# A change to a kernel

A Trainium2 kernel in raw Bass. Each change is traced through the code before it is run; then its result is given, and at the end why.

## The inputs

From the reference program:

~~~python
kernel_name = 'mk_decoder_preln_d2_seqx_r8_6d664f'
~~~

The reference program's inputs, by name, type and shape:

~~~text
x: float32 [2, 512, 128]
ctx_768: float32 [2, 77, 96]
L0_attn_cons_vec: float32 [16]
L0_attn_Wq: float32 [128, 128]
L0_attn_bq: float32 [128]
L0_attn_Wk: float32 [128, 128]
L0_attn_bk: float32 [128]
L0_attn_Wv: float32 [128, 128]
L0_attn_bv: float32 [128]
L0_attn_cg_W: float32 [128, 16]
L0_attn_cg_b: float32 [16]
L0_attn_am_W: float32 [16, 16]
L0_attn_am_b: float32 [16]
L0_attn_ca_Win: float32 [128, 384]
L0_attn_ca_bin: float32 [384]
L0_attn_ca_Wout: float32 [128, 128]
L0_attn_ca_bout: float32 [128]
L0_attn_mc_Win: float32 [128, 384]
L0_attn_mc_bin: float32 [384]
L0_attn_mc_Wout: float32 [128, 128]
L0_attn_mc_bout: float32 [128]
L0_attn_Wo: float32 [128, 128]
L0_attn_bo: float32 [128]
L0_xattn_Wq: float32 [128, 128]
L0_xattn_bq: float32 [128]
L0_xattn_Wk: float32 [96, 128]
L0_xattn_bk: float32 [128]
L0_xattn_Wv: float32 [96, 128]
L0_xattn_bv: float32 [128]
L0_xattn_Wo: float32 [128, 128]
L0_xattn_bo: float32 [128]
L0_ffn_centroids: float32 [8, 128]
L0_ffn_routing_bias: float32 [8]
L0_ffn_Wfc_r: float32 [8, 512, 128]
L0_ffn_Wproj_r: float32 [8, 128, 512]
L0_ffn_Wfc_sh: float32 [2, 512, 128]
L0_ffn_Wproj_sh: float32 [2, 128, 512]
L1_attn_qkv_w: float32 [384, 128]
L1_attn_qkv_b: float32 [384]
L1_attn_proj_w: float32 [128, 128]
L1_attn_proj_b: float32 [128]
L1_xattn_Wq: float32 [128, 128]
L1_xattn_bq: float32 [128]
L1_xattn_Wk: float32 [96, 128]
L1_xattn_bk: float32 [128]
L1_xattn_Wv: float32 [96, 128]
L1_xattn_bv: float32 [128]
L1_xattn_W1: float32 [128, 256]
L1_xattn_b1: float32 [256]
L1_xattn_W2: float32 [256, 128]
L1_xattn_b2: float32 [128]
L1_ffn_Wg: float32 [16, 128]
L1_ffn_W1: float32 [16, 128, 128]
L1_ffn_W2: float32 [16, 64, 128]
L1_ffn_Ws1: float32 [128, 256]
L1_ffn_Ws2: float32 [128, 128]
~~~

## The kernel

This version passes the check below. Parts that the changes do not touch are left out, as marked.

~~~python
from contextlib import ExitStack
import numpy as np
import concourse.bass as bass
from concourse import mybir
F32 = mybir.dt.float32
BF16 = mybir.dt.bfloat16
F32R = mybir.dt.float32r
ALU = mybir.AluOpType
ACT = mybir.ActivationFunctionType
AX = mybir.AxisListType
P = 128
D = 128
NB, S = 2, 512
# ... lines 14 to 17 left out
CTX_PAD = 80
# ... lines 19 to 23 left out
class Sems:
    def __init__(self, nc, ctx):
        self.nc, self.ctx, self.made = nc, ctx, {}
# ... lines 27 to 35 left out
class Chain:
    def __init__(self, eng, sem):
        self.eng, self.sem, self.n = eng, sem, 0
# ... lines 39 to 42 left out
class LayerNorm:
    def __init__(self, K, tag, banks=(0, 1)):
        self.K, self.tag, self.banks = K, tag, banks
        self.stats_done = K.sem(f"{tag}_stats_done")
        self.aggr_done = K.sem(f"{tag}_aggr_done")
        self.std_ready = K.sem(f"{tag}_std_ready")
        self.rstd_ready = K.sem(f"{tag}_rstd_ready")
        self.xn_ready = K.sem(f"{tag}_xn_ready")
        self.turned = K.sem(f"{tag}_turned")
        self.h_ready = K.sem(f"{tag}_h_ready")
        self.h_by_dve = K.sem(f"{tag}_h_by_dve")
    def table(self, act):
        K, nc = self.K, self.K.nc
        nc.scalar.activation(K.warm[:, :], K.eps[:, :], ACT.Sqrt)
    def stats(self, dve, b):
        K, nc = self.K, self.K.nc
# ... lines 59 to 64 left out
        K, nc = self.K, self.K.nc
# ... lines 66 to 73 left out
        K, nc = self.K, self.K.nc
# ... lines 75 to 81 left out
        K, nc = self.K, self.K.nc
# ... lines 83 to 87 left out
        K, nc = self.K, self.K.nc
# ... lines 89 to 95 left out
        K, nc = self.K, self.K.nc
# ... lines 97 to 108 left out
class Job:
    stride = None
    def __init__(self, q, k, v, rows, heads, hd, b, key_tiles, q0, k0, out, scale, width, mparts, after=()):
        self.q, self.k, self.v, self.rows = q, k, v, rows
        self.heads, self.hd, self.b, self.key_tiles, self.q0, self.k0 = heads, hd, b, key_tiles, q0, k0
        self.out, self.scale, self.width, self.mparts = out, scale, width, mparts
        self.after = after
        self.after_v = self.after_b = ()
        self.G = len(heads)
        self.keys = sum(n for _, n in key_tiles)
        self.stride = self.stride or self.keys
        if self.keys > 512 // self.G:
            self.a_blocks = [([qt], [[j], [j + 1]]) for j in range(0, self.G, 2) for qt in range(TPB)]
        else:
            self.a_blocks = [([qt, qt + 1], [list(range(self.G))] * 2) for qt in range(0, TPB, 2)]
        self.units = [(kt, j) for kt in range(len(key_tiles)) for j in range(self.G)]
# ... lines 125 to 133 left out
    def products(self, heads, q0):
        return [(c * self.keys, self.keys, self.q_at(j, q0, P, 0), self.k_at(j, self.k0, self.keys, 0))
                for c, j in enumerate(heads)]
# ... lines 137 to 162 left out
class StripJob(Job):
    def __init__(self, q, k, v, strip, b, out, scale, mparts, first=0, count=4):
        super().__init__(q, k, v, 32, list(range(4 * strip + first, 4 * strip + first + count)), 8, b, KEY_TILES, b * S,
                         b * S, out, scale, 32, mparts)
        self.strip, self.first = strip, first
    def q_at(self, j, t0, n, more):
        row = 32 * (self.first + j)
        return self.q[row:row + 32, self.strip, t0:t0 + n]
    def k_at(self, j, t0, n, more):
        row = 32 * (self.first + j)
        return self.k[row:row + 32, self.strip, t0:t0 + n]
    def max_rows(self, part):
        row = 32 * self.first + 8 * (3 - self.strip) + part
        return self.q[row:row + 32 * (self.G - 1) + 1:32, self.strip, self.q0:self.q0 + S]
class Attention:
    A_SLOTS, B_SLOTS, P_SLOTS = 2, 3, 10
    A_PLACES = (0, 1, 1, 2)
    held_lead = 8
# ... lines 181 to 187 stand in the diff
        self.a_scores_ready = K.sem(f"{tag}_a_scores_ready")
        self.a_max_done = K.sem(f"{tag}_a_max_done")
        self.m_turned = K.sem(f"{tag}_m_turned")
        self.m_first_part = K.sem(f"{tag}_m_first_part")
        self.b_scores_ready = K.sem(f"{tag}_b_scores_ready")
        self.probs_ready = K.sem(f"{tag}_probs_ready")
        self.pv_done = K.sem(f"{tag}_pv_done")
        self.o_evacuated = K.sem(f"{tag}_o_evacuated")
        self.o_turned = K.sem(f"{tag}_o_turned")
        self.sums_inverted = K.sem(f"{tag}_sums_inverted")
        self.misc_read = K.sem(f"{tag}_misc_read")
        self.m_landed = [K.sem(f"{tag}_m_landed{i}") for i in range(lead + 1)]
        self.landed_at = []
        for u, job in enumerate(jobs):
            self.landed_at.append(32 + (self.landed_at[u - lead - 1] if u > lead else 0))
        self.a_at, self.unit_at, self.pv_at = {}, {}, {}
        self.group_end = []
        a = g = v = 0
        for u, job in enumerate(jobs):
            for i in range(len(job.a_blocks)):
                self.a_at[u, i] = a
                a += 1
            for i, (kt, j) in enumerate(job.units):
                self.unit_at[u, i] = g
                g += 1
                if j == job.G - 1:
                    self.group_end.append((g - 1, u, kt))
                    self.pv_at[u, kt] = v
                    v += 1
# ... lines 217 to 222 stand in the diff
            if read:
                before = uses[-self.A_SLOTS] if len(uses) >= self.A_SLOTS else None
                self.free_at[step] = (before, read)
                self.bank_of[step] = self.A_BANK + 2 * (len(uses) % self.A_SLOTS)
                uses.append(read)
    def counted(self, sem):
        self.count[sem.name] = self.count.get(sem.name, 0) + 1
        return sem, self.count[sem.name]
# ... lines 231 to 233 left out
        return self.counted(self.misc_read) if step[0] in "MT" else None
    def _schedule(self, extras, held):
        order, jobs = self.order, self.jobs
        todo, late = list(self.group_end), []
        g = 0
        def flush(upto, jobs_to=len(jobs)):
            for at, step in [x for x in late if x[0] <= upto]:
                order.append(step)
                late.remove((at, step))
            while todo and todo[0][0] <= upto - self.V_LAG and todo[0][1] < jobs_to:
                _, u, kt = todo.pop(0)
                order.append(("V", u, kt))
                if kt == len(jobs[u].key_tiles) - 1:
                    order.append(("E", u, 0))
                    late.append((upto + self.T_LAG, ("T", u, 0)))
        starts = [0, *held, len(jobs)]
        for first, end in zip(starts, starts[1:]):
            if first:
                before = g
                while late or [x for x in todo if x[1] < first]:
                    flush(before, first)
                    before += 1
                order += extras.get(("held", first), [])
            blocks = [(u, i) for u in range(first, end) for i in range(len(jobs[u].a_blocks))]
            units = [(u, i) for u in range(first, end) for i in range(len(jobs[u].units))]
            issued, whole = 0, []
            for n, (u, i) in enumerate(units):
                wanted = min(len(blocks), (self.held_lead if first else self.lead_blocks)
                             + 2 * (n // 4) + self.A_PLACES[n % 4] + min(n // 4, self.lead_growth))
                turn, whole = whole, []
                while issued < wanted:
                    v, at = blocks[issued]
                    order.append(("A", v, at))
                    issued += 1
                    order += [("M", w, 0) for w in turn]
                    turn = []
                    if at == len(jobs[v].a_blocks) - 1:
# ... lines 271 to 274 left out
                order += [("M", w, 0) for w in turn]
                if u in whole:
                    order.append(("M", u, 0))
                    whole = []
                order.append(("B", u, i))
                order += extras.get(g, [])
                flush(g)
                g += 1
        while todo or late:
# ... lines 284 to 289 stand in the diff
        before = self.free_at[step][0]
        if before:
            pe.wait_ge(*before)
    def m_count(self, u):
# ... lines 294 to 299 left out
        pass
    def extra_sync(self, sp, step):
        pass
    def tensor(self, pe):
# ... lines 304 to 309 stand in the diff
            job = self.jobs[u]
            if kind == "A":
                tiles, heads = job.a_blocks[i]
                n = self.a_at[u, i]
                if i == 0:
                    for s, value in job.after:
                        pe.wait_ge(s, value)
                self.slot_free(pe, step)
                for half in range(2):
                    bank = self.bank_of[step] + half
                    q0 = job.q0 + tiles[half % len(tiles)] * P
                    for at, size, rows, keys in job.products(heads[half], q0):
                        last = nc.tensor.matmul(ps[:, bank, at:at + size], rows, keys, start=True, stop=True,
                                                skip_group_check=True)
# ... lines 324 to 331 left out
            elif kind == "B":
                kt, j = job.units[i]
                g = self.unit_at[u, i]
                if i == 0:
                    pe.wait_ge(self.m_landed[u % (self.lead + 1)], self.landed_at[u])
# ... lines 337 to 345 left out
            elif kind == "V":
                start, size = job.key_tiles[i]
                g = [self.unit_at[u, n] for n, (kt, _) in enumerate(job.units) if kt == i]
# ... lines 349 to 354 left out
                for j in range(job.G):
                    slot = g[j] % self.P_SLOTS
                    last = nc.tensor.matmul(
                        ps[job.width * j:job.width * (j + 1), self.O_BANK, :],
                        job.v[0:size, job.b, i, job.heads[j], :], self.probs[0:size, slot, :],
                        start=(i == 0), stop=(i == len(job.key_tiles) - 1), skip_group_check=True)
                last.then_inc(self.pv_done, 1)
            elif kind == "T":
# ... lines 363 to 365 left out
                for qt in range(TPB):
                    last = nc.tensor.transpose(ps[:, self.bank_of[step], qt * rows:(qt + 1) * rows],
                                               self.osb[0:rows, u % 2, qt * P:(qt + 1) * P], K.ident[0:rows, 0:rows])
                last.then_inc(self.o_turned, 1)
    def vector(self, dve):
        nc, ps = self.K.nc, self.K.ps
        turned = 0
        for step in self.order:
            kind, u, i = step
            if kind not in "AMBVET":
                self.extra_vector(dve, step)
                continue
            job = self.jobs[u]
            if kind == "A":
# ... lines 380 to 382 left out
                if i == 0 and u > self.lead:
                    dve.wait_ge(self.m_turned, u - self.lead)
                bank = self.bank_of[step]
                scores = ps[:, bank:bank + 2, 0:len(heads[0]) * job.stride]
# ... lines 387 to 394 left out
            elif kind == "M":
                dve.wait_ge(self.m_first_part, u + 1)
                part = job.mparts[0:job.G, u % (self.lead + 1), :, :]
                first = part[:, 0, :] if part.dtype == BF16 else as_f32(part[:, 0, :])
                nc.vector.tensor_tensor(part[:, 1, :], ps[0:job.G, self.bank_of[step], :], first, ALU.subtract) \
                    .then_inc(self.misc_read, 1)
            elif kind == "E" and self.evacuate_on_vector:
# ... lines 402 to 405 left out
                nc.vector.tensor_copy(self.osb[0:rows, u % 2, :], ps[0:rows, self.O_BANK, :])                     .then_inc(self.o_evacuated, 1)
# ... lines 407 to 421 left out
    def scalar(self, act):
        nc, ps = self.K.nc, self.K.ps
        for step in self.order:
# ... lines 425 to 440 left out
            elif kind == "M":
                slot = u % (self.lead + 1)
                act.wait_ge(self.m_turned, u + 1)
                if u > self.lead:
                    act.wait_ge(self.m_landed[slot], self.landed_at[u - self.lead - 1])
                nc.scalar.copy(job.mparts[0:job.G, slot, 0, :], ps[0:job.G, self.bank_of[step], :]) \
                    .then_inc(self.m_first_part, 1)
            elif kind == "E" and not self.evacuate_on_vector:
# ... lines 449 to 452 left out
                nc.scalar.copy(self.osb[0:rows, u % 2, :], ps[0:rows, self.O_BANK, :]).then_inc(self.o_evacuated, 1)
    def sync(self, sp):
        for step in self.order:
# ... lines 456 to 469 left out
class Stacks:
    def __init__(self, K, tag, items, slots, bufs, bank):
        self.K, self.items, self.slots, self.bank = K, items, slots, bank
        self.full, self.rest, self.parts = bufs
        self.projected = K.sem(f"{tag}_projected")
        self.gate_done = K.sem(f"{tag}_gate_done")
        self.f_by_act = K.sem(f"{tag}_f_by_act")
        self.f_by_dve = K.sem(f"{tag}_f_by_dve")
        self.part1_done = K.sem(f"{tag}_part1_done")
        self.rest_done = K.sem(f"{tag}_rest_done")
        self.part2_done = K.sem(f"{tag}_part2_done")
        self.part3_done = K.sem(f"{tag}_part3_done")
        self.v_done = K.sem(f"{tag}_v_done")
        self.cut = [n for n, it in enumerate(items) if it["kind"] in "qk"]
        self.stacked = [K.sem(f"{tag}_stacked{i}") for i in range(len(self.cut))]
# ... lines 485 to 512 left out
    def pe_project(self, pe, n):
        K, nc, it = self.K, self.K.nc, self.items[n]
        bank = self.bank(n)
# ... lines 516 to 524 left out
        K, nc, it = self.K, self.K.nc, self.items[n]
# ... lines 526 to 551 left out
    def dve_read(self, dve, n):
        K, nc, it = self.K, self.K.nc, self.items[n]
        bank = self.bank(n)
        if it["kind"] == "v":
            dve.wait_ge(self.projected, n + 1)
            for t, (at, size) in enumerate(it["tiles"]):
                last = nc.vector.tensor_tensor(
                    it["dst"](t, size),
                    K.ps[0:size, bank, t * D:(t + 1) * D].rearrange("p (h d) -> p h d", d=it["hd"]),
                    it["bias"][0:size, :].rearrange("p (h d) -> p h d", d=it["hd"]), ALU.add)
            last.then_inc(self.v_done, 1)
        elif it.get("gated"):
# ... lines 564 to 567 left out
            nc.vector.scalar_tensor_tensor(out=self.full[:, self._m(n) % self.slots, 0:cols],
                                           in0=K.ps[:, bank, 0:cols], scalar=it["bias"], in1=K.gate[:, 0:cols],
                                           op0=ALU.add, op1=ALU.mult).then_inc(self.f_by_dve, 1)
    def split(self, eng, ops, first=0, end=None):
        for m, n in list(enumerate(self.cut))[first:end]:
# ... lines 573 to 580 left out
            if it["parts"] == 2:
                ops.tensor_tensor(self._part(n, 1), full, as_f32(self._part(n, 0)), ALU.subtract) \
                    .then_inc(self.rest_done, 1)
                continue
# ... lines 585 to 590 left out
    def loads(self, n):
        it = self.items[n]
        if it.get("step"):
            pairs = PAIRS if it["parts"] == 3 else PASSES
            places = [(pair[it["kind"] == "k"], it["stack"][c::it["step"], :, it["s0"]:it["s0"] + it["cols"]])
                      for c, pair in enumerate(pairs)]
            return sorted(places, key=lambda x: x[0])
        places, row, hd, count = [], 0, it["hd"], it["parts"]
        for size in range(count, 0, -1):
            for part in range(size):
                at = row + hd * (part if it["kind"] == "q" else size - 1 - part)
                places.append((part, it["stack"][at:at + hd, :, it["s0"]:it["s0"] + it["cols"]]))
            row += size * hd
        return sorted(places, key=lambda x: x[0])
    def load(self, eng, n, first=0, end=None):
# ... lines 606 to 608 left out
        m, count = self._m(n), it["parts"]
        if it.get("filled"):
            eng.wait_ge(*it["filled"])
        for part, dst in self.loads(n)[first:end]:
            if part == 0:
                eng.wait_ge(self.part1_done, m + 1)
            elif count == 2:
# ... lines 616 to 619 left out
            eng.dma_start(as_f32(dst) if dst.dtype == F32R else dst, as_f32(src) if count == 2 else src) \
# ... lines 621 to 628 left out
def interleaved(nc, out, w, moving, sides):
    size = P // sides
    for s in range(sides):
        last = nc.tensor.matmul(out[s * size:(s + 1) * size], w[:, s::sides], moving, start=True, stop=True,
                                skip_group_check=True)
# ... lines 634 to 640 left out
def three_passes(nc, out, weights, moving, start, stop):
    for i, (a, b) in enumerate(PASSES):
        last = nc.tensor.matmul(out, weights(a), moving(b), start=(start and i == 0), stop=(stop and i == 2),
                                skip_group_check=True)
    return last
def attention_buffers(sb, tag, where):
    return (sb("probs_" + tag, [P, Attention.P_SLOTS, 512], F32, where), sb("osb_" + tag, [P, 2, 512], F32, where),
            sb("negmax_" + tag, [P, 5, TPB, 4], F32, where))
BF16_ONES = float(np.frombuffer(np.array([0x3F803F80], np.uint32).tobytes(), np.float32)[0])
# ... lines 650 to 655 stand in the diff
            pe.wait_ge(ready, i + 1)
        nc.tensor.transpose(K.ps[:, bank0 + i // TPB, P * (i % TPB):P * (i % TPB) + P], src[:, i, :],
                            K.ident[:, :]).then_inc(sem, 1)
SQUARES = ["L0_attn_Wq", "L0_attn_Wk", "L0_attn_Wv", "L0_attn_cg_W", "L0_attn_ca_Wq", "L0_attn_ca_Wk",
# ... lines 660 to 668 left out
def decoder_kernel(nc, A, out):
    ctx = ExitStack()
    with ctx:
        K = Kernel()
        K.nc = nc
        K.sem = Sems(nc, ctx)
        def sb(name, shape, dt=F32, where=ctx):
            return where.enter_context(nc.sbuf_tensor(name, shape, dt))
        K.ps = ctx.enter_context(nc.psum_tensor("ps", [P, 8, 512], F32))
        K.x_tok = sb("x_tok", [P, NT, D])
        K.h_ft = sb("h_ft", [P, NB * S])
        K.xn = sb("xn", [P, NT, D])
        K.stats = sb("stats", [P, NT, 6])
        K.mv = sb("mv", [P, NT, 2])
        K.std = sb("std", [P, 2, NT])
        K.eps = sb("eps", [P, 1])
        K.warm = sb("warm", [P, 1])
        K.ident = sb("ident", [P, P])
        K.inv = sb("inv", [P, 64])
        K.by_strip = sb("columns_by_strip", [P, len(COLUMNS)])
        K.gate = sb("gate", [P, HALF])
        y_ft = sb("y_ft", [CTX_D, NB * CTX_LEN])
        tok_a = sb("tok_a", [P, NT, D])
        ft_a = sb("ft_a", [P, NB * S])
        W, col, row = {}, {}, {}
        squares_sb = sb("square_weights", [P, len(SQUARES), D])
        context_sb = sb("context_weights", [CTX_D, len(CONTEXT_WEIGHTS), D])
# ... lines 696 to 701 stand in the diff
            W[n] = context_sb[:, i, :]
        for i, n in enumerate(COLUMNS):
            col[n] = columns_sb[:, i:i + 1]
        for i, n in enumerate(ROWS):
# ... lines 706 to 717 left out
        with ExitStack() as st:
            packed = [(squares_sb, "squares"), (columns_sb, "columns"), (rows_sb, "rows"), (modulation, "modulation"),
# ... lines 720 to 731 left out
        X = CrossTiles(K, sb, W, row, y_ft)
# ... lines 733 to 750 left out
class GatedAttention(Attention):
    lead_growth = 4
    def __init__(self, K, stk, stk_prologue, bufs, jobs, lead, prologue, extras, held, W, col, row):
        self.stk, self.stk_prologue, self.W, self.col, self.row = stk, stk_prologue, W, col, row
        self.tok_a, self.tok_b, self.ft_a, self.c_ft = bufs[3:]
        self.mix_read_act = K.sem("mix_read_act")
        self.mix_read_dve = K.sem("mix_read_dve")
        self.mix_ready = K.sem("mix_ready")
# ... lines 759 to 765 stand in the diff
        for s in self.mixes:
            steps += (s[0], s[2]) in (("C", 1), ("D", 1))
            self.step_at[s] = steps
    def read_when(self, step):
        kind, u, i = step
        if kind == "P" and u >= self.stk_prologue:
            return self.stk.read_when(u)
        if kind in "CD":
            return self.counted(self.mix_read_act if i == 0 else self.mix_read_dve)
        return super().read_when(step)
    def read(self, step):
        return self.free_at[step][1]
    def last_turned(self, eng, b, meta):
        u = max(n for n, j in enumerate(self.jobs) if j.b == b and j.meta == meta)
        eng.wait_ge(*self.free_at["T", u, 0][1])
    def extra_tensor(self, pe, step):
        K, nc, ps, bank = self.K, self.K.nc, self.K.ps, self.bank_of.get(step)
        kind, b, i = step
# ... lines 784 to 793 left out
        if kind not in "CD":
# ... lines 795 to 797 left out
        if i == 0 or (kind, i) == ("C", 2):
            self.last_turned(pe, b, kind == "D")
            src = self.tok_b if i == 0 else self.tok_a
            for t in range(TPB):
                last = nc.tensor.transpose(ps[:, bank, t * P:(t + 1) * P], src[:, b * TPB + t, :], K.ident[:, :])
        elif i == 1:
            pe.wait_ge(*self.read((kind, b, 0)))
            w = self.W["L0_attn_ca_Wout" if kind == "C" else "L0_attn_mc_Wout"]
            last = nc.tensor.matmul(ps[:, bank, :], w[:, :], self.ft_a[:, half], start=True, stop=True)
        else:
            pe.wait_ge(self.c_ready, NB + b + 1)
            for t in range(TPB):
                last = nc.tensor.matmul(ps[:, bank, t * P:(t + 1) * P],
                                        self.ft_a[:, b * S + t * P:b * S + (t + 1) * P],
                                        self.W["L0_attn_Wo"][:, :], start=True, stop=True, skip_group_check=True)
        last.then_inc(self.mix_ready, 1)
    def extra_scalar(self, act, step):
        kind, b, i = step
# ... lines 816 to 821 left out
        elif kind in "CD" and i == 0:
# ... lines 823 to 828 left out
        K, nc = self.K, self.K.nc
        kind, b, i = step
# ... lines 831 to 835 left out
        if kind not in "CD" or i == 0:
# ... lines 837 to 866 left out
        kind, n, _ = step
# ... lines 868 to 872 left out
def gated_attention(K, sb, st, A, W, col, row, packed, weights, tok_a, ft_a, w_ident, x_loaded, w_loaded):
# ... lines 874 to 890 left out
    def q_or_k(kind, w, b, stack, hd, parts, h=None, **more):
        weights, bias = W["L0_attn_" + w][:, :], "L0_attn_" + w.replace("W", "b")
        items.append(dict(kind=kind, w=weights, sides=PAIR_SIDES if parts == 3 else 1,
                          bias=(col_at if parts == 3 else col)[bias], h=h or K.h_ft, t0=b * S, cols=S, s0=b * S,
                          stack=stack, hd=hd, parts=parts, **more))
    def v_of(w, b, v, hd, h=None, **more):
        items.append(dict(kind="v", w=W["L0_attn_" + w][:, :], bias=row["L0_attn_" + w.replace("W", "b")],
                          h=h or K.h_ft, cols=S, hd=hd, tiles=[(b * S + t * P, P) for t in range(TPB)],
                          dst=lambda t, size: v[0:size, b, t, :, 0:hd], **more))
# ... lines 900 to 902 left out
        items.append(dict(kind="gate", w=W["L0_attn_cg_W"][:, :], bias=gate_bias[:, :], h=K.h_ft, t0=b * S,
                          cols=S, sides=PAIR_SIDES))
# ... lines 905 to 913 left out
    PROLOGUE = 4
# ... lines 915 to 922 left out
        for g, count in groups:
# ... lines 924 to 933 left out
    jobs = []
    for b in range(NB):
        jobs += jobs_of("gated", b, (7 * b, 7 * b + 2, 7 * b + 3))
        jobs += jobs_of("causal", b, (7 * b + 4, 7 * b + 5, 7 * b + 6))
    for b in range(NB):
        jobs += jobs_of("meta", b, (14 + 3 * b, 15 + 3 * b, 16 + 3 * b))
    def item_steps(first, n, at, extras, gap=2):
        for i in range(n):
            extras.setdefault(2 * (at + gap * i), []).append(("P", first + i, 0))
            extras.setdefault(2 * (at + gap * i + 1), []).append(("Q", first + i, 0))
            extras.setdefault(2 * (at + gap * i + 2), []).append(("R", first + i, 0))
    extras = {}
    item_steps(4, 3, 1, extras)
    item_steps(7, 4, 12, extras)
    item_steps(11, 3, 40, extras)
    for i in range(3):
        extras.setdefault(2 * (46 + i), []).append(("C", 0, i))
    item_steps(14, 3, 50, extras)
    for at, step in ((168, ("C", 1, 0)), (170, ("C", 1, 1)), (172, ("C", 1, 2)), (174, ("P", 17, 0)),
                     (175, ("P", 18, 0))):
        extras.setdefault(at, []).append(step)
    held = 15
    W_AT = (183, 185, 187, 189)
    extras["held", held] = [("Q", 17, 0), ("Q", 18, 0), ("R", 17, 0), ("R", 18, 0), ("P", 19, 0)] + [("D", 0, 0), ("D", 0, 1), ("D", 0, 2)]
    extras["end"] = [("D", 1, 0), ("D", 1, 1), ("D", 1, 2)]
    prologue = [("P", n, 0) for n in range(PROLOGUE)]
    for a in range(WeightQuant.COUNT):
        extras.setdefault(W_AT[a], []).append(("W", a, 0))
    prologue += [(kind, n, 0) for kind in "QL" for n in range(PROLOGUE)]
    bufs = (*attention_buffers(sb, "0", st), tok_a, tok_b, ft_a, c_ft)
    att = GatedAttention(K, stk, PROLOGUE, bufs, jobs, 2, prologue, extras, (held,), W, col, row)
    ln = LayerNorm(K, "ln0")
    x_second = K.sem("x_second")
    gate_ready, gate_sum = K.sem("gate_ready"), K.sem("gate_sum")
    late_loaded = K.sem("late_loaded")
    att.weights = weights
    att.ln = ln
    att.late_loaded = (late_loaded, 16 * (len(packed) - 3))
    squares = packed[0][0]
# ... lines 973 to 975 left out
    with nc.Block() as block:
        @block.sync
        def _(sp):
            sp.dma_start(K.x_tok[:, 0:TPB, :], x_tiles[:, 0:TPB, :]).then_inc(x_loaded, 16)
            sp.dma_start(squares[:, 0:FIRST_SQUARES, :], A["squares"][:, 0:FIRST_SQUARES, :]).then_inc(w_loaded, 16)
# ... lines 981 to 983 left out
            sp.dma_start(squares[:, FIRST_SQUARES:, :], A["squares"][:, FIRST_SQUARES:, :]).then_inc(late_loaded, 16)
# ... lines 985 to 987 left out
            att.sync(sp)
        @block.scalar
        def _(act):
# ... lines 991 to 997 left out
            act.wait_ge(gate_sum, 3)
            att.scalar(act)
# ... lines 1000 to 1016 left out
        def _(pe):
            pe.wait_ge(w_ident, 3)
            pe.wait_ge(w_loaded, 16 * 4)
            interleaved(nc, K.ps[:, 7, 0:1], W["L0_attn_am_W"], W["L0_attn_cons_vec"][:, :], PAIR_SIDES) \
                .then_inc(gate_ready, 1)
            for at, sides in ((32, PAIR_SIDES), (64, STRIP_SIDES)):
                interleaved(nc, K.ps[:, 7, at:at + len(COLUMNS)], K.ident, packed[1][0][:, :], sides) \
                    .then_inc(gate_ready, 1)
            ln.tensor(pe)
            ln.wait_half(pe, 0)
            att.tensor(pe)
        @block.vector
        def _(dve):
            fill_stack(nc.vector, q16[:, :, :], 0).then_inc(made_q, 1)
            for b in range(NB):
                dve.wait_ge((x_loaded, x_second)[b], 16)
                ln.stats(dve, b)
            for b in range(NB):
                ln.normalise(dve, b)
            dve.wait_ge(gate_ready, 3)
            summed = Chain(dve, gate_sum)
# ... lines 1038 to 1044 left out
            att.weight_chain = Chain(dve, K.sem("weights_quantised"))
            att.vector(dve)
def attention_block(nc, att):
    with nc.Block() as block:
        @block.sync
        def _(sp):
            att.sync(sp)
        @block.scalar
        def _(act):
            att.scalar(act)
        @block.tensor
        def _(pe):
            att.tensor(pe)
        @block.vector
        def _(dve):
            att.vector(dve)
# ... lines 1061 to 1071 left out
def cross_attention_wide(K, sb, st, W, col, row, A, y_ft, tok_a, ft_a, late, ffn0_loaded, rest_loaded):
    nc = K.nc
    wfc, wproj, w1, w2, ws1, ws2, xw1, xw2 = late
    NK = CTX_LEN
# ... lines 1076 to 1086 left out
    with nc.Block() as block:
# ... lines 1088 to 1098 left out
        def _(pe):
            nc.tensor.matmul(K.ps[:, 7, 0:NB * NK], W["L0_xattn_Wk"][:, :], y_ft[:, :], start=True,
                             stop=True).then_inc(n["kv_done"], 1)
            for b in range(NB):
                nc.tensor.matmul(K.ps[0:NK, 6, b * D:(b + 1) * D], y_ft[:, b * NK:(b + 1) * NK],
                                 W["L0_xattn_Wv"][:, :], start=True, stop=True,
                                 skip_group_check=True).then_inc(n["kv_done"], 1)
# ... lines 1106 to 1111 left out
            for i in range(NT):
                if i % TPB == 0:
                    pe.wait_ge(n["q_out"], i // TPB + 1)
                nc.tensor.matmul(K.ps[:, 4 + i // TPB, (i % TPB) * NK:(i % TPB + 1) * NK], qx[:, i * P:(i + 1) * P],
                                 kx[:, (i // TPB) * NK:(i // TPB + 1) * NK], start=True, stop=True,
                                 skip_group_check=True).then_inc(n["s_done"], 1)
# ... lines 1118 to 1126 left out
            for i in range(NT):
                if i % TPB == 0:
                    pe.wait_ge(n["o_out"], i // TPB + 1)
                nc.tensor.matmul(K.ps[:, 4 + i // TPB, P * (i % TPB):P * (i % TPB) + P],
                                 ft_a[:, i * P:(i + 1) * P], W["L0_xattn_Wo"][:, :], start=True, stop=True,
                                 skip_group_check=True).then_inc(n["y_done"], 1)
# ... lines 1133 to 1199 left out
class QuantTiles:
    BANK = (2, 4, 6)
    def __init__(self, K, sb):
        self.v = sb("v_q", [P, NB, TPB, 16, 32])
        self.wT = sb("wqT", [P, 4, D])
        self.bias = sb("qkv_bias", [1, 3, D])
        self.ones_row = sb("ones_row", [1, 512])
        self.ones = sb("ones_rows", [6, P])
        self.round = sb("plus_round", [P, 1])
        self.ends = sb("x_ends", [P, 2, NB])
        self.strip = sb("strip_rows", [P, 2, 4, 4])
        self.picked = sb("strip_picked", [P, 2, 4])
        self.bounds = sb("strip_bounds", [P, 2, 2, 4])
        self.ident = sb("ident_bf16", [P, P], BF16)
# ... lines 1214 to 1246 left out
class CrossTiles:
    def __init__(self, K, sb, W, row, y_ft):
        keys = NB * CTX_LEN
        self.K, self.W, self.row, self.y_ft = K, W, row, y_ft
        self.q = sb("qs_x", [P, 4, NB * S], F32R)
        self.k = sb("ks_x", [P, 4, 4, NB * CTX_PAD], F32R)
        self.v = sb("v_x", [P, NB, 1, 16, 32])
        self.full = sb("full_kx", [P, keys])
        self.parts = sb("parts_kx", [P, 2, keys], F32R)
        self.n = {x: K.sem("kx_" + x) for x in ("made", "projected", "full", "first", "second", "v_out", "stacked")}
# ... lines 1257 to 1268 left out
    def project(self, pe, bank):
        K, nc, keys = self.K, self.K.nc, NB * CTX_LEN
        interleaved(nc, K.ps[:, bank, 0:keys], self.W["L1_xattn_Wk"], self.y_ft[:, :], STRIP_SIDES) \
            .then_inc(self.n["projected"], 1)
        for b in range(NB):
            nc.tensor.matmul(K.ps[0:CTX_LEN, bank, 256 + b * D:256 + (b + 1) * D],
                             self.y_ft[:, b * CTX_LEN:(b + 1) * CTX_LEN], self.W["L1_xattn_Wv"][:, :], start=True,
                             stop=True, skip_group_check=True).then_inc(self.n["projected"], 1)
    def first_parts(self, act, bank):
        K, nc = self.K, self.K.nc
# ... lines 1279 to 1281 left out
        nc.scalar.activation(self.parts[:, HIGH, :], product, ACT.Identity, bias=bias).then_inc(self.n["first"], 1)
    def split(self, pool):
        pool.wait_ge(self.n["full"], 1)
        pool.wait_ge(self.n["first"], 1)
        self.K.nc.gpsimd.tensor_tensor(self.parts[:, LOW, :], self.full[:, :], as_f32(self.parts[:, HIGH, :]),
                                       ALU.subtract).then_inc(self.n["second"], 1)
    def values(self, dve, bank):
        K, nc = self.K, self.K.nc
        dve.wait_ge(self.n["made"], self.MADE)
        dve.wait_ge(self.n["first"], 1)
# ... lines 1292 to 1296 left out
    def load(self, sp):
        n, loads = self.n, 0
        sp.wait_ge(n["made"], 5)
        for c, (_, part) in enumerate(PASSES):
            sp.wait_ge(n[("first", "second")[part]], 1)
# ... lines 1302 to 1308 left out
def experts_gelu(K, sb, st, W, routing_b, wfc, wproj, ffn0_loaded, nc, Q, X, weights, columns_sb):
    E, NS, FT = 8, 2, 4
# ... lines 1311 to 1327 left out
    order = list(range(E, E + NS)) + list(range(E))
    work = [(e, b) for e in order[:-2] for b in range(NB)] + [(e, b) for b in range(NB) for e in order[-2:]]
    final = {b: max(g for g, w in enumerate(work) if w[1] == b) for b in range(NB)}
    before = {g: max([p for p in range(g) if work[p][1] == b], default=None) for g, (_, b) in enumerate(work)}
# ... lines 1332 to 1338 left out
    def cut_high(act, k):
        if k >= WS:
            act.wait_ge(n["fc_done"], PER * (k - WS + 1))
        nc.scalar.copy(wfc2[:, k % WS, HIGH, :], wfc[:, order[k], :]).then_inc(n["w_high"], 1)
# ... lines 1343 to 1346 left out
    with nc.Block() as block:
        @block.tensor
        def _(pe):
            ln.tensor(pe)
            ln.wait(pe)
            for i in range(NT):
                nc.tensor.matmul(K.ps[:, 7, i * E:(i + 1) * E], K.h_ft[:, i * P:(i + 1) * P],
                                 W["L0_ffn_centroids"][:, :], start=True, stop=True,
                                 skip_group_check=True).then_inc(n["raw_done"], 1)
# ... lines 1356 to 1367 left out
            def proj(m):
# ... lines 1369 to 1373 left out
                for i in range(TPB):
                    last = nc.tensor.matmul(K.ps[:, y_bank(g), i * P:(i + 1) * P], hid[:, m % SLOTS, i * P:(i + 1) * P],
                                            wproj[:, FT * e + f, :], start=(f == 0 and i == 0), stop=(f == FT - 1),
                                            skip_group_check=True)
# ... lines 1378 to 1398 left out
            pe.wait_ge(X.n["first"], 1)
# ... lines 1400 to 1538 left out
class Ranges:
    NEG_MIN, MAX, SCALE, INV, LOW, HIGH = range(6)
    def __init__(self, nc, tile, w):
        self.nc, self.tile, self.w = nc, tile, w
# ... lines 1543 to 1576 left out
class WeightQuant:
    COUNT = 4
    def __init__(self, K, sb, qkv_w, proj_w):
        self.K = K
        self.out = sb("weights_quantised", [P, self.COUNT, D])
        self.ranges = [Ranges(K.nc, sb(f"weight_range{a}", [P, 6, 1]), 1) for a in range(self.COUNT)]
        self.src = [qkv_w[:, 0, :], qkv_w[:, 1, :], qkv_w[:, 2, :], proj_w[:, :]]
# ... lines 1584 to 1589 left out
class QuantAttention(Attention):
    lead_growth = 4
class Spread:
    def __init__(self, K, tag, bank, w, tops, ones):
        self.K, self.bank, self.n, self.tops, self.ones = K, bank, 2 * w, tops, ones
        self.reduced = K.sem(f"{tag}_reduced")
        self.turned = K.sem(f"{tag}_turned")
        self.diagonal = K.sem(f"{tag}_diagonal")
        self.spread = K.sem(f"{tag}_spread")
    def tensor(self, pe, ends):
        K, nc, n = self.K, self.K.nc, self.n
        pe.wait_ge(self.reduced, 1)
        nc.tensor.transpose(K.ps[0:n, self.bank, 0:P], ends, K.ident[:, :]).then_inc(self.turned, 1)
        pe.wait_ge(self.diagonal, 1)
        nc.tensor.matmul(K.ps[:, self.bank, P:P + n], self.ones[0:n, :], self.tops[0:n, 1:1 + n], start=True,
                         stop=True, skip_group_check=True).then_inc(self.spread, 1)
    def vector(self, dve, chain):
        K, nc, n = self.K, self.K.nc, self.n
        dve.wait_ge(self.turned, 1)
        chain(nc.vector.tensor_reduce(self.tops[0:n, 0:1], K.ps[0:n, self.bank, 0:P], AX.X, ALU.max))
# ... lines 1610 to 1612 left out
        return K.ps[:, self.bank, P:P + n]
def quantised_attention(K, sb, st, row, Q, tok_a, ft_a, nc):
# ... lines 1615 to 1631 left out
    n = {x: K.sem("q1_" + x) for x in ("x_scale", "x_quant", "w_high", "w_low", "w_v", "q_done", "k_done", "v_done",
                                       "reduced", "ranges", "q_scaled", "k_scaled", "v_scaled", "k_first", "q_ints0", "k_ints0", "q_ints1", "k_ints1",
                                       "v_ints", "v_ready", "first_strip", "strips", "score_scale", "o_scaled",
# ... lines 1635 to 1638 left out
    def half(b):
        return slice(b * S, (b + 1) * S)
    jobs = []
    for b in range(NB):
# ... lines 1643 to 1655 stand in the diff
    with nc.Block() as block:
        @block.tensor
        def _(pe):
            for b in range(NB):
                nc.tensor.matmul(K.ps[:, BANK[2] + b, :], Q.ones_row[0:1, 0:P],
                                 Q.bias[0:1, 2, :].unsqueeze(1).broadcast_to([1, TPB, D]), start=True, stop=False,
                                 skip_group_check=True)
            pe.wait_ge(n["w_high"], 1)
            for a in range(2):
                for b in range(NB):
                    pe.wait_ge(n["x_quant"], b + 1)
                    nc.tensor.matmul(K.ps[:, BANK[a] + b, :], w_high[:, a, :], xq[:, half(b)], start=False, stop=False,
                                     skip_group_check=True)
                    pe.wait_ge(n["w_low"], 1)
                    nc.tensor.matmul(K.ps[:, BANK[a] + b, :], w_low[:, a, :], xq[:, half(b)], start=False, stop=True,
                                     skip_group_check=True).then_inc((n["q_done"], n["k_done"])[a], 1)
            pe.wait_ge(n["w_v"], 1)
            for b in range(NB):
                for i in range(TPB):
                    tokens = slice(b * S + i * P, b * S + (i + 1) * P)
                    last = nc.tensor.matmul(K.ps[:, BANK[2] + b, i * P:(i + 1) * P], as_f32(xq[:, tokens]), w_v[:, :],
                                            start=False, stop=True, skip_group_check=True)
                last.then_inc(n["v_done"], 1)
            spread_qkv.tensor(pe, qkv_range.tile[:, 0:2, :].rearrange("p e a -> p (e a)"))
            att.tensor(pe)
            spread_out.tensor(pe, out_range.tile[:, 0:2, :].rearrange("p e a -> p (e a)"))
            for i in range(NT):
                pe.wait_ge(n["o_ints"], i // TPB + 1)
                nc.tensor.matmul(K.ps[:, 4 + i // TPB, P * (i % TPB):P * (i % TPB) + P], o_ints[:, i, :],
                                 Q.ident[:, :], start=True, stop=True, skip_group_check=True) \
                    .then_inc(n["o_turned"], 1)
            for i in range(NT):
                if i % TPB == 0:
                    pe.wait_ge((n["o_out0"], n["o_out1"])[i // TPB], 1)
                nc.tensor.matmul(K.ps[:, 2 + i // TPB, P * (i % TPB):P * (i % TPB) + P], ft_a[:, i * P:(i + 1) * P],
                                 Q.wT[:, 3, :], start=True, stop=True, skip_group_check=True).then_inc(n["y_done"], 1)
        @block.scalar
        def _(act):
# ... lines 1694 to 1698 left out
            for a, b in ((0, 0), (0, 1), (1, 1), (2, 0), (2, 1)):
                nc.scalar.activation(t[:, a, half(b)], K.ps[:, BANK[a] + b, :], ACT.Identity, bias=Q.round[:, :],
                                     scale=qkv_range.column(Ranges.INV, a)) \
                    .then_inc((n["q_scaled"], n["k_scaled"], n["v_scaled"])[a], 1)
            nc.scalar.activation(K.warm[:, :], K.eps[:, :], ACT.Exp)
            act.wait_ge(n["score_scale"], 1)
            att.scalar(act)
# ... lines 1706 to 1708 left out
        def _(dve):
# ... lines 1710 to 1736 left out
            dve.wait_ge(n["q_scaled"], 1)
            qkv_range.ints(nc.vector, ints[:, 0, half(0)], t[:, 0, half(0)], 0).then_inc(n["q_ints0"], 1)
            dve.wait_ge(n["k_ints0"], 1)
            strip_of(nc.vector, 1, 0, 0).then_inc(n["first_strip"], 1)
            dve.wait_ge(n["q_ints0"], 1)
            strip_of(nc.vector, 0, 0, 0).then_inc(n["first_strip"], 1)
# ... lines 1743 to 1745 left out
            att.vector(dve)
            dve.wait_ge(*att.free_at["T", len(jobs) - 1, 0][1])
# ... lines 1748 to 1773 left out
        def _(pool):
            def values(b):
                pool.wait_ge(n["v_scaled"], b + 1)
# ... lines 1777 to 1784 left out
            pool.wait_ge(n["first_strip"], 2)
# ... lines 1786 to 1789 left out
            for a, scaled, done in ((0, (n["q_scaled"], 2), n["q_ints1"]), (1, (n["k_scaled"], 1), n["k_ints1"])):
# ... lines 1791 to 1799 left out
        def _(sp):
            att.sync(sp)
def cross_attention_heads(K, sb, st, W, col, row, X, tok_a, ft_a, xw1, xw2, rest_loaded, nc):
    NK = CTX_LEN
# ... lines 1804 to 1806 left out
    q_low = sb("q_low_x", [P, NB * S], F32R, st)
    mparts = sb("mparts_x", [4, 5, 2, 512], F32R, st)
    s = {k: [K.sem(f"x1_{k}{b}") for b in range(NB)] for k in ("projected", "high", "low", "stacked")}
    bias = X.bias("L1_xattn_bq")
    jobs = [CrossJob(X.q, X.k, X.v, 32, list(range(g, g + 4)), 8, b, [(0, NK)], b * S, b * CTX_PAD, tok_a, 8.0 ** -0.5,
# ... lines 1812 to 1818 stand in the diff
        dve.wait_ge(s["high"][b], 1)
        nc.vector.scalar_tensor_tensor(out=q_low[:, half(b)], in0=K.ps[:, 4 + b, :], scalar=bias,
                                       in1=as_f32(q_high[:, half(b)]), op0=ALU.add, op1=ALU.subtract) \
            .then_inc(s["low"][b], 1)
# ... lines 1823 to 1828 left out
    with nc.Block() as block:
        @block.sync
        def _(sp):
            load(sp, 0, (0, 2))
            load(sp, 1, (0, 1, 2))
            att.sync(sp)
        @block.tensor
        def _(pe):
# ... lines 1837 to 1841 left out
            att.tensor(pe)
        @block.scalar
        def _(act):
# ... lines 1845 to 1852 left out
            att.scalar(act)
        @block.vector
        def _(dve):
# ... lines 1856 to 1858 left out
            att.vector(dve)
    n = {k: K.sem("x1_" + k) for k in ("o_turned", "o_out", "h_done", "h_out", "y_done", "added")}
    with nc.Block() as block:
        @block.tensor
        def _(pe):
# ... lines 1864 to 1870 left out
            for i in range(NT):
                if i % TPB == 0:
                    pe.wait_ge(n["h_out"], 2 * (i // TPB + 1))
                for f in range(2):
                    last = nc.tensor.matmul(K.ps[:, 6 + i // TPB, P * (i % TPB):P * (i % TPB) + P],
                                            relu[:, f, i * P:(i + 1) * P], xw2[:, f, :], start=(f == 0),
                                            stop=(f == 1), skip_group_check=True)
# ... lines 1878 to 1891 left out
def experts_silu(K, sb, st, W, w1, w2, ws1, ws2, out, rest_loaded, nc, Q):
    E, NP_ = 16, 8
# ... lines 1894 to 1913 left out
    def bank(m):
# ... lines 1915 to 1929 left out
    with nc.Block() as block:
        @block.tensor
        def _(pe):
            ln.tensor(pe)
            ln.wait(pe)
            def raw():
                for i in range(NT):
                    nc.tensor.matmul(K.ps[:, 7, i * E:(i + 1) * E], K.h_ft[:, i * P:(i + 1) * P],
                                     W["L1_ffn_Wg"][:, :], start=True, stop=True,
                                     skip_group_check=True).then_inc(n["raw_done"], 1)
# ... lines 1940 to 1957 left out
            def down(m):
# ... lines 1959 to 1963 left out
                for i in range(TPB):
                    last = nc.tensor.matmul(K.ps[:, b, i * P:(i + 1) * P], hid[:, m % SLOTS, i * P:(i + 1) * P],
                                            raw_down(k), start=(k == 0 and i == 0), stop=(k == NP_),
                                            skip_group_check=True)
                last.then_inc(n["hid_used"], 1)
            AHEAD = SHARED + 2
            for m in range(M + LAG):
# ... lines 1971 to 1974 left out
                if m == AHEAD - 1:
                    pe.wait_ge(n["made"], 4)
                    pe.wait_ge(n["comb_ready"], 1)
                    for i in range(NT):
                        nc.tensor.matmul(K.ps[0:PARTS, 6 + i // TPB, P * (i % TPB):P * (i % TPB) + P],
                                         parts[:, i, :], Q.ident[:, :], start=True, stop=True,
                                         skip_group_check=True).then_inc(n["comb_turned"], 1)
# ... lines 1982 to 1991 left out
        def _(act):
# ... lines 1993 to 2000 left out
            for m in range(M):
# ... lines 2002 to 2007 left out
                nc.scalar.activation(sg[:, m % 3, :], K.ps[:, bank(m) + 1, :], ACT.Silu).then_inc(n["silu_done"], 1)
# ... lines 2009 to 2089 left out
    A = {"x": I["x"], "ctx_768": np.transpose(I["ctx_768"], (2, 0, 1)).reshape(CTX_D, NB * CTX_LEN)}
# ... lines 2091 to 2167 left out
~~~

## The check

Each version is built for the chip and then run in the instruction-level simulator with its race detector on. The run must end, and the outputs must be finite and agree with the reference within bounds. A version can fail by a data race, a semaphore race, a deadlock, NaN or inf, wrong values, a read of memory that it has not written, or a refusal by the build. The simulator fills memory that was never written with NaN and refuses most reads of bytes that still belong to an earlier tile. The race detector takes semaphore waits and drains, with what follows from them, as order. Queue order serves between TensorE's matmuls and transposes, except in the row-tile case below; on another engine it does not order a compute instruction's write after an earlier compute instruction's read, whatever the distance. It also counts as data races, when nothing orders them, two engines on one PSUM bank and 32-partition quadrant, reads included; two matmuls from different row tiles of one tiling mode into one bank and quadrant; and two Pool instructions in which different Q7 cores both read or both write the same 16 partitions, the cores being counted from each operand's start partition. A wait on an engine's compute instruction covers its earlier compute instructions. Most reads of SBUF or PSUM bytes last written under another tensor's name are refused, padding included.

## Change 1, to the kernel above

~~~diff
--- before.py
+++ after.py
@@ -181,7 +181,8 @@
     lead_growth = 0
     V_LAG, T_LAG = 4, 4
     A_BANK, B_BANK, O_BANK = 0, 4, 7
-    def __init__(self, K, tag, jobs, lead, lead_blocks, probs, osb, negmax, prologue=(), extras=None, held=(), evacuate_on_vector=False):
+    def __init__(self, K, tag, jobs, lead, lead_blocks, probs, osb, negmax, prologue=(), extras=None, held=(), evacuate_on_vector=False,
+                 busy=(0, 0, 7)):
         self.evacuate_on_vector = evacuate_on_vector
         self.K, self.jobs, self.lead, self.lead_blocks = K, jobs, lead, lead_blocks
         self.probs, self.osb, self.negmax = probs, osb, negmax
@@ -217,6 +218,7 @@
         self.pv_of_unit = [next(n for n, (e, _, _) in enumerate(self.group_end) if e >= i) for i in range(g)]
         self.order = list(prologue)
         self._schedule(extras or {}, held)
+        self._keep_busy(*busy)
         self.free_at, self.count, self.bank_of, uses = {}, {}, {}, []
         for step in self.order:
             read = self.read_when(step)
@@ -284,6 +286,15 @@
             flush(g)
             g += 1
         order += extras.get("end", [])
+    def _keep_busy(self, first, each, bank):
+        head = next(n for n, step in enumerate(self.order) if step[0] == "V")
+        order, count = [], first
+        for step in self.order[:head]:
+            if step[0] == "A":
+                order += [("K", count, bank)] if count else []
+                count, bank = each, self.O_BANK
+            order.append(step)
+        self.order = order + self.order[head:]
     def mx(self, u):
         return self.negmax[:, u % (self.lead + 1), :, :]
     def slot_free(self, pe, step):
@@ -304,6 +315,9 @@
         K, nc, ps = self.K, self.K.nc, self.K.ps
         for step in self.order:
             kind, u, i = step
+            if kind == "K":
+                keep_busy(K, i, u)
+                continue
             if kind not in "AMBVET":
                 self.extra_tensor(pe, step)
                 continue
@@ -650,6 +664,10 @@
 def fill_stack(ops, stack, value):
     flat = stack.rearrange("p h t -> p (h t)").bitcast(F32)
     return ops.memset(flat, BF16_ONES if value else 0.0)
+def keep_busy(K, bank, count):
+    for _ in range(count):
+        K.nc.tensor.matmul(K.ps[:, bank, 3 * P:4 * P], K.squares[:, 0, :], K.squares[:, 1, :], start=True, stop=True,
+                           skip_group_check=True)
 def turn_tiles(nc, pe, K, src, bank0, ready, sem, first=0, count=NT):
     for i in range(first, first + count):
         if ready is not None:
@@ -696,6 +714,7 @@
         columns_sb = sb("bias_columns", [P, len(COLUMNS)])
         rows_sb = sb("bias_rows", [P, len(ROWS), D])
         modulation = sb("modulation", [16, D + 1])
+        K.squares = squares_sb
         for i, n in enumerate(SQUARES):
             W[n] = squares_sb[:, i, :]
         for i, n in enumerate(CONTEXT_WEIGHTS):
@@ -759,7 +778,8 @@
         self.mix_step = K.sem("mix_step")
         self.c_ready = K.sem("c_ready")
         self.bias_added = K.sem("bias_added")
-        super().__init__(K, "att0", jobs, lead, 8, *bufs[:3], prologue=prologue, extras=extras, held=held)
+        super().__init__(K, "att0", jobs, lead, 8, *bufs[:3], prologue=prologue, extras=extras, held=held,
+                         busy=(16, 2, 7))
         self.mixes = [s for s in self.order if s[0] in "CD"]
         self.mix_at = {s: n + 1 for n, s in enumerate(self.mixes)}
         steps, self.step_at = 0, {}
@@ -1643,13 +1663,14 @@
         for g in range(4):
             for first, count in [(0, 2), (2, 2)] if g == b == 0 else [(0, 4)]:
                 jobs.append(StripJob(q, k, Q.v, g, b, tok_a, score_scale, mparts, first, count))
-    jobs[0].after = [(n["first_strip"], 2), (n["q_scaled"], 2)]
+    jobs[0].after = [(n["first_strip"], 2), (n["q_scaled"], 2), (n["v_scaled"], 2)]
     for u in range(2, len(jobs)):
         jobs[u].after = [(n["strips"], 2 * (u - 1))]
     jobs[0].after_b = [(n["k_first"], 1), (n["k_scaled"], 1), (n["v_scaled"], 2)]
     for b in range(NB):
         jobs[5 * b].after_v = [(n["v_ready"], b + 1)]
-    att = QuantAttention(K, "attq", jobs, 2, 8, *attention_buffers(sb, "q", st), evacuate_on_vector=True)
+    att = QuantAttention(K, "attq", jobs, 2, 8, *attention_buffers(sb, "q", st), evacuate_on_vector=True,
+                         busy=(12, 2, 1))
     def strip_of(ops, which, g, b):
         return ops.tensor_scalar((q, k)[which][:, g, half(b)], ints[:, which, half(b)], Q.low(which, g),
                                  Q.high(which, g), ALU.max, ALU.min)
@@ -1812,7 +1833,7 @@
                      32, mparts) for b in range(NB) for g in (0, 4, 8, 12)]
     for b in range(NB):
         jobs[4 * b].after = [(s["stacked"][b], 48)]
-    att = Attention(K, "attx", jobs, 4, 6, *attention_buffers(sb, "x", st))
+    att = Attention(K, "attx", jobs, 4, 6, *attention_buffers(sb, "x", st), busy=(6, 2, 7))
     def half(b):
         return slice(b * S, (b + 1) * S)
     def low_part(dve, b):
~~~

### Trace

1. The hunks in order.
- `Attention.__init__` gains `busy=(0, 0, 7)`, and `_keep_busy(*busy)` runs after `_schedule`, before the loop that assigns `bank_of` and `free_at`.
- `_keep_busy` puts `("K", count, bank)` before each "A" ahead of the first "V".
- `tensor` turns a "K" into `keep_busy(K, i, u)`.
- `keep_busy` writes `K.ps[:, bank, 3*P:4*P]` from `K.squares[:, 0, :]` and `[:, 1, :]`.
- `K.squares = squares_sb` is a new name for an existing tensor.
- The gated block passes (16, 2, 7), the quantised one (12, 2, 1), the wide cross one (6, 2, 7).
- `jobs[0].after` in the quantised block gains `(n["v_scaled"], 2)`.

2. `_keep_busy` by hand for the gated block. `count, bank` start at 16, 7. The first "A" is preceded by `("K", 16, 7)`, then `count, bank = each, self.O_BANK` gives 2, 7. The second and a middle "A" are each preceded by `("K", 2, 7)`, up to the last "A" before the first "V". Unpacking `kind, u, i = step` gives u=16, i=7, and `keep_busy(K, i, u)` has signature `(K, bank, count)`, so bank 7 and count 16. The arguments are not swapped. For the quantised block the first is bank 1 with 12, later ones bank 7 with 2.

3. Does the new step upset the other walkers of `order`? In `read_when`, "K" is not "P" and not in "CD", and the base ends with `return self.counted(self.misc_read) if step[0] in "MT" else None`. `if read:` then gives it no slot, so A's bank rotation is unchanged. In `vector`, `if kind not in "AMBVET"` sends it to `extra_vector`, where the printed guard is `if kind not in "CD" or i == 0`. `scalar`, `sync` and their extra methods are partly left out; the printed branches test other letters. The tuple-keyed `a_at`, `unit_at` and `pv_at` computed in `__init__` come from `jobs`, which is not changed.

4. The operands. Output is 128 columns of fp32, 512 bytes at byte 1536 of a 2 KiB bank, so it stays in one bank. Both inputs are fp32 SBUF `[128, 128]`. `start=True` clears written-bits of the whole bank. Is an accumulation open there? V opens its group in bank 7 only from the first "V", and every "K" lies before it. In the quantised block the open accumulation was the V projection in banks 6 and 7; its last matmul precedes `att.tensor` on the same queue. The Trainium skill states on its TensorE page that matmuls start and complete in program order, so no later accumulate meets cleared bits.

5. Who writes `K.squares[:, 0:2, :]` before the first read? `sp.dma_start(squares[:, 0:FIRST_SQUARES, :], ...).then_inc(w_loaded, 16)` and `pe.wait_ge(w_loaded, 16 * 4)` come before `att.tensor(pe)`. Slots 0 and 1 are `L0_attn_Wq` and `L0_attn_Wk`, needed by the projections. `FIRST_SQUARES` is not printed. `squares_sb` uses the default `where=ctx`, so it survives into the later blocks. This closes for all three blocks as far as printed.

6. Quantised block, first "K" on bank 1. The projections use `BANK = (2, 4, 6)` plus b, so banks 2 to 7. Bank 1 is not among them. The Spread bank is set in left-out lines; it would be the only other reader there before the first A. A matmul of 128 rows then a 32-row A into bank 1 with only the queue between: a collision? The check names different row tiles of one tiling mode, while these are different modes. The ones-row matmul of one partition followed by 128-row matmuls into banks 6 and 7 shows the same kind of sequence.

7. Quantised block, later "K" on bank 7. ACT reads bank 7 in `K.ps[:, BANK[a] + b, :]` with a=2, b=1, the second `v_scaled` increment. The first A now waits `v_scaled >= 2` before any `("K", 2, 7)`. ACT issues those activations before `att.scalar(act)` and they need only PE projections and the range, so no cycle arises. DVE range reductions of bank 7 precede the range that ACT's scale reads. This ordering closes.

8. Wide cross block: the query projections land in `K.ps[:, 4 + b, :]`, banks 4 and 5, read by ACT and DVE there. Bank 7 is not among those printed; A uses 0 to 3, B 4 to 6. The first "V" writes bank 7 on the same PE queue as the last "K", and E reads after `pv_done`. No reader of bank 7 is unordered in the printed lines.

9. Gated block, first "K": 16 matmuls on bank 7. PE itself wrote bank 7 at column 0, and from columns 32 and 64, with `gate_ready` up to 3, and DVE, after `dve.wait_ge(gate_ready, 3)`, reads those sums under the `gate_sum` chain. Is PE ordered after those reads? Disjoint columns do not help: the PSUM page of the Trainium skill puts the collision at bank and quadrant. PE's printed waits are `ln.tensor(pe)`, `ln.wait_half(pe, 0)`, then prologue P steps; A's `after` waits come behind the K. ACT waits `gate_sum, 3`, yet PE has no printed wait on anything ACT does after that.

10. What could close step 9? DVE's lines 1038 to 1044 follow the gate wait and may hold DVE's share of the normalised copy (`h_by_dve`), which `wait_half` could await; a wait there would cover the earlier gate reads. Those lines, the body of `wait_half` and the projections' waits are left out, so the order is neither shown nor refuted. Prologue banks are also left out.

11. Weighing. Scheduling, operand legality, bank 7 in the quantised block and the cross block hold as printed. The riskiest access is the gated block's first "K" on bank 7 beside DVE's gate reads; its closing line, if any, is the half wait behind DVE's later LayerNorm work. If that wait does not cover DVE, a PSUM data race is met first. The added `v_scaled` wait shows bank 7 ownership handled in the neighbouring block. The forecast leans to a pass, with a data race as the alternative.

Verdict before the run: it passes the check (chance of passing: 60 in 100).

### Result

The version failed with a data race.

~~~text
PsumBankConflict: PSUM bank conflict (core 0): PE WRITE(ps) and the earlier DVE READ(ps) both use PSUM bank 7, partitions 0-31, and nothing orders them: the earlier instruction is DVE instruction #30 and engine PE is only synchronized with DVE instructions through #27.
Prior Instruction I-2453 : DVE TensorTensor out=[dt.float32@gate_bias_set:[[1, 128], [1, 1]]] in=[dt.float32@ps_set+3584:[[4096, 128], [1, 1]], dt.float32@columns_by_pair_set+9:[[19, 128], [1, 1]]] op=AluOpType.add  update:S[gate_sum]++1
Current Instruction I-1074 :  PE Matmult out=[dt.float32@ps_set+3968:[[4096, 128], [1, 128]]] in=[dt.float32@square_weights_set+128:[[2048, 128], [1, 128]], dt.float32@square_weights_set:[[2048, 128], [1, 128]]] start_tensor_calc=True stop_tensor_calc=True tile_size=(128, 128) tile_position=(0, 0) 
~~~

## Trying a fix

Step 9 found it: the write at 3968, column 384 of bank 7, is the gated block's first "K"; the DVE read at 3584, instruction #30, increments `gate_sum`, while PE is ordered only through #27. PE must wait for `gate_sum` 3, as ACT does, before `att.tensor(pe)`.

~~~diff
--- before.py
+++ after.py
@@ -1045,4 +1045,5 @@
             ln.tensor(pe)
             ln.wait_half(pe, 0)
+            pe.wait_ge(gate_sum, 3)
             att.tensor(pe)
         @block.vector
~~~

`gate_sum` 3 likely covers instruction #30 and the other gate reads. PE has issued the `gate_ready` producers and `ln.tensor(pe)` before the wait, and ACT already waits for the same count before its attention work, so no cycle is expected. The prologue projections preceded this "K" without a bank 7 report. The remaining risk is a hidden conflict in the quantised block, whose Spread bank is not printed, or in the cross block. Chance of passing: 82 in 100.

The patched version passed the check.

The run confirms that the wait orders PE behind the DVE read and that nothing else in the check fails; the patched version was not run on a chip. It cures the fault. "PE must wait for `gate_sum` 3" says more than is shown: the repair needs a count that covers #30, and lines 1038 to 1044 are left out. Standing before `att.tensor(pe)`, the wait also holds back the prologue projections, which the reported pair does not ask for; it needs the wait only before the first "K".

## Why change 1 failed

The deciding rule, in the check and on the Trainium skill's PSUM page, goes by bank and quadrant. Before the change, the block's "V" came to bank 7 after a "B" that waits `m_landed`. "M" on DVE, behind the gate reads in queue order, likely feeds that semaphore; the sync lines are not printed. On a chip, that page says, an overlap raises `PSUM_COLLISION` and mostly returns wrong data, so harm is possible where timing overlaps; not run.

The trace in hindsight. Step 9 asked the right question and found the pair. Step 10 then kept a way out open by supposing "a wait there would cover the earlier gate reads", and step 11 leaned to a pass on it. That supposition had no printed line behind it.

The printed LayerNorm work could not close the pair. `ln.normalise(dve, b)` for both halves stands before `dve.wait_ge(gate_ready, 3)`, so a PE wait on that work says nothing of the later gate reads. The message confirms that no later wait closed the gap: PE was ordered three instructions short of the read.

Steps 2 and 4 were right about bank 7, the count 16 and byte 1536. Steps 7 and 8 meet no objection: the patched version keeps both later blocks unchanged and passes. The block that steps 1 and 8 call the wide cross block is `cross_attention_heads`; `cross_attention_wide` is not touched by the change.

To carry over. When filler matmuls are put ahead of a block's first use of a PSUM bank, list every earlier read or write of that bank and quadrant by another engine, and find for each a PE wait that covers it, directly or through another engine. Disjoint columns do not separate them, and another engine's wait orders PE only if PE in turn waits for something that comes after it.
